# A change to a kernel

A Trainium2 kernel in raw Bass. Each change is traced through the code before it is run; then its result is given, and at the end why.

## The inputs

From the reference program:

~~~python
kernel_name = 'mk_metaformer_d1_conv_nchw256_r4_5e6be4'
~~~

The reference program's inputs, by name, type and shape:

~~~text
x: float32 [8, 64, 16, 16]
L0_conv_w_qkv: float32 [192, 64]
L0_conv_w_dw: float32 [192, 1, 5, 5]
L0_conv_w_pw: float32 [24, 8, 8]
L0_conv_w_proj: float32 [64, 128]
L0_conv_bn_gamma: float32 [64]
L0_conv_bn_beta: float32 [64]
L0_conv_bn_mean: float32 [64]
L0_conv_bn_var: float32 [64]
L0_ffn_Wg: float32 [64, 8]
L0_ffn_bg: float32 [8]
L0_ffn_W1: float32 [8, 64, 256]
L0_ffn_b1: float32 [8, 256]
L0_ffn_W2: float32 [8, 256, 64]
L0_ffn_b2: float32 [8, 64]
~~~

## The kernel

This version passes the check below. Parts that the changes do not touch are left out, as marked.

~~~python
from contextlib import ExitStack
import concourse.bass as bass
from concourse import mybir
import numpy as np
F32 = mybir.dt.float32
F32R = mybir.dt.float32r
ALU = mybir.AluOpType
ACT = mybir.ActivationFunctionType
AX = mybir.AxisListType
B, C, H, W = 8, 64, 16, 16
N = H * W
G, I = 24, 8
QKV = G * I
DY = DX = 5
PAD = DY // 2
HEADS = 16
HD = HEADS * I
HH = HD // 2
KW = HH + 1
NW = HD + HEADS
E, HID, KC = 8, 256, 2
PAIRS = B // 2
TILES = 4
PT = TILES * 128
GM = 32
GZ = GM * (PAIRS - 1)
GW = 2 * GZ + GM
LN_C_EPS, LN_T_EPS, BN_EPS, ATT_EPS = 1e-6, 1e-5, 1e-5, 1e-15
C_CENTER, C_ONES = 0, 128
C_IDENT = C_ONES + 2
C_HEAD = C_IDENT + 128
C_PAR = C_HEAD + HEADS
C_IOTA = C_PAR + 2
C_END = C_IOTA + E
SELW = (2 * W - 1) * I
LOW = 64
def constants():
    c = np.zeros((128, C_END), np.float32)
    p = np.arange(128)
    half = p // C
    same = half[:, None] == half[None, :]
    c[:, C_CENTER:C_CENTER + 128] = np.eye(128) - same / C
    c[:, C_ONES:C_ONES + 2] = (half[:, None] == np.arange(2)) / C
    c[:, C_IDENT:C_IDENT + 128] = np.eye(128)
    c[:, C_HEAD:C_HEAD + HEADS] = (p // I)[:, None] == np.arange(HEADS)
    c[:, C_PAR:C_PAR + 2] = ((p // H) % 2)[:, None] == np.arange(2)
    c[:, C_IOTA:C_IOTA + E] = np.arange(E)
    s = np.zeros((DX, I, 2 * W - 1, I), np.float32)
    for dx in range(DX):
        for i in range(I):
            s[dx, i, dx - PAD + W - 1, i] = 1
    both = np.zeros((LOW + DX * I, SELW), np.float32)
    both[0:DX * I] = both[LOW:] = s.reshape(DX * I, SELW)
    return c, both
def build(nc, x, w_qkv, w_dw, w_pw, w_proj, vectors, wg, w1, b1, w2, b2, consts, select, out):
    ctx = ExitStack()
    with ctx:
        def sb(name, shape, dt=F32):
            return ctx.enter_context(nc.sbuf_tensor(name, shape, dt))
        def sem(name):
            return ctx.enter_context(nc.semaphore(name))
        X = sb("X", [128, 4 * N])
        CST = sb("CST", [128, C_END])
        SELF = sb("SELF", [LOW + DX * I, SELW])
        WDF = sb("WDF", [LOW + DX * I, G * DY])
        PW = sb("PW", [128, G, I])
        WQ = sb("WQ", [128, 2 * QKV])
        WP = sb("WP", [128, C])
        VEC = sb("VEC", [128, 4 * C + E])
        WG = sb("WG", [128, GW])
# ... lines 71 to 74 left out
        INV = sb("INV", [128, 2, C])
        BIAS = sb("BIAS", [128, C])
        HALF = sb("HALF", [128, C])
        EULER = sb("EULER", [128, 16])
        EPS1 = sb("EPS1", [128, 1])
        WPS = sb("WPS", [128, 2, C])
        WPM = sb("WPM", [128, 1])
        SEL = sb("SEL", [LOW + DX * I, SELW], F32R)
        WD = sb("WD", [LOW + DX * I, G * DY], F32R)
        WGH, WGL = sb("WGH", [128, GW], F32R), sb("WGL", [128, GW], F32R)
        W1H, W1L = sb("W1H", [128, E * HID], F32R), sb("W1L", [128, E * HID], F32R)
        RS = sb("RS", [128, G, DY, W])
        BAND = sb("BAND", [128, G * DY * 128])
        XC = sb("XC", [128, 4 * N])
        SQ = sb("SQ", [128, 4 * N])
        DEV1 = sb("DEV1", [128, 16])
        NWT = sb("NWT", [128, 3, 16])
        R1 = sb("R1", [128, 8, 2])
        MS = sb("MS", [128, 16, 3 * HD])
        QP = sb("QP", [128, G, H * B])
        XB = sb("XB", [128, 2, 16, C])
        XBM = sb("XBM", [128, 16])
        SQ2 = sb("SQ2", [128, 2, TILES, C + 1])
        KR = sb("KR", [128, PAIRS, 4, HD])
        VM = sb("VM", [128, PAIRS, 2, 4, 2, KW])
        KV = sb("KV", [128, 2, 2, NW])
        DEN = sb("DEN", [128, 2, TILES, HEADS])
        SM = sb("SM", [128, PAIRS, 2, TILES])
        XS = sb("XS", [128, PAIRS, PT], F32R)
        PLACE = sb("PLACE", [128, 16, E], mybir.dt.uint32)
        GAP = sb("GAP", [128, 5, 16])
        WDN = sb("WDN", [128, PAIRS, 2, 2, E])
        band = BAND[:, :].rearrange("p (g d m) -> p g d m", g=G, d=DY)
        taken = [0]
        def late(*dims):
            first = taken[0]
            taken[0] += int(np.prod(dims))
            assert taken[0] <= G * DY * 128
            names = " ".join("abcde"[:len(dims)])
            return BAND[:, first:taken[0]].rearrange(f"p ({names}) -> p {names}", **dict(zip("abcde", dims)))
        HRING = 4
        hidden = late(HRING, PT)
        QT = late(2, 2, N)
        ATT = late(2, TILES, HD)
        ATTT = late(2, PT)
        X2 = late(8, 2, C)
        XC2 = late(2, TILES, C)
        XN = late(2, TILES, C)
        XHL = late(2, TILES, 2, C)
        LOGITS = late(16, E)
        LARGEST = late(16, E)
        ONEHOT = late(2, 16, E)
        WB = late(2, E, N)
        WIDE = late(E // 2, 2, 2, 2, C)
        outs = XC[:, :].rearrange("p (s n) -> p s n", s=PAIRS)
        GATES = SQ[:, 0:PT]
        WY = SQ[:, PT:PT + 2 * N].rearrange("p (k n) -> p k n", k=2)
        CEN = CST[:, C_CENTER:C_CENTER + 128]
        ONES = CST[:, C_ONES:C_ONES + 2]
        IDT = CST[:, C_IDENT:C_IDENT + 128]
        PAR = CST[:, C_PAR:C_PAR + 2]
        PS = ctx.enter_context(nc.psum_tensor("PS", [128, 8, 512], F32))
        SOFTMAX_PARTS = slice(0, TILES), slice(TILES, PAIRS * TILES)
        CENTER_BANKS, VAR_BANK = (0, 1), 6
        RS_BANK0 = 3
        QKV_RING = (7, 0, 1, 2)
        XT_BANKS = (3, 4)
        CONV_RING = (5, 6, 7, 0)
        LAST_Q_BANK = 1
        CHAIN_BANK = (6, 0, 2, 4)
        Y_BANK0 = 0
        H_RING = (6, 7)
        MISC = (4, 5)
        MISC_USES = 1 + E // 2
        MISC_SLOT = (6, 7, 9, 9, 10, 11, 13, 14, 15, 16, 18, 19, 20, 21, 21, 23, 24, 24, 26, 29)
        x_in, centre_in = [sem("x_in_0"), sem("x_in_1")], sem("centre_in")
        cst_in, sel_in, pw_in, wq_in = sem("cst_in"), sem("sel_in"), sem("pw_in"), sem("wq_in")
        vec_in, w1_in, w2_in = sem("vec_in"), sem("w1_in"), sem("w2_in")
        b1_in, b2_in, wp_in = sem("b1_in"), sem("b2_in"), sem("wp_in")
        wq_zero, wg_zero = sem("wq_zero"), sem("wg_zero")
        pads_set = sem("pads_set")
        sel_high, wd_split = sem("sel_high"), sem("wd_split")
        rs_ready, rs_copied, rs_copied_v = sem("rs_ready"), sem("rs_copied"), sem("rs_copied_v")
        centred, xc_ready, sq_ready = sem("centred"), sem("xc_ready"), sem("sq_ready")
        var_ready, dev1_ready, r1_ready = sem("var_ready"), sem("dev1_ready"), sem("r1_ready")
        qkv_ready, scaled_v, scaled_s = sem("qkv_ready"), sem("scaled_v"), sem("scaled_s")
        qp_first, qp_ready = sem("qp_first"), sem("qp_ready")
        band_v, band_s = sem("band_v"), sem("band_s")
        conv_ready, conv_moved = sem("conv_ready"), sem("conv_moved")
        xt_ready, xb_ready = sem("xt_ready"), sem("xb_ready")
        bn_guarded, inv_ready, wps_ready = sem("bn_guarded"), sem("inv_ready"), sem("wps_ready")
        w_high, w_low = sem("w_high"), sem("w_low")
        ones_set, k_ready, v_ready, v_more = sem("ones_set"), sem("k_ready"), sem("v_ready"), sem("v_more")
# ... lines 168 to 172 left out
        A_KV, A_NUM, A_ATTT, A_XT = 1, 2, 3, 4
        B_QT, B_NUM, B_PROJ = 1, 2, 3
# ... lines 175 to 178 left out
        h_ready, gelu_done, w2_done, y_read = sem("h_ready"), sem("gelu_done"), sem("w2_done"), sem("y_read")
        out_ready, stored = sem("out_ready"), sem("stored")
        v_chain = sem("v_chain")
        def by_pixel(k):
            return PS[:, CENTER_BANKS[k], :].rearrange("p (t q r) -> p r q t", q=4, r=4)
        def pair_tokens(t, k):
            return t[:, 512 * k:512 * k + 512].rearrange("p (r q t) -> p r q t", q=4, r=4)
        def qkv_heads(j, h):
            pair, xr = divmod(j, 4)
            return (MS[:, 4 * (2 * h + pair) + xr, 0:3 * HD].rearrange("p (q h i) -> p h q i", q=3, i=I)[:, 0:8],
                    PS[:, QKV_RING[j % 4], QKV * h:QKV * h + QKV].rearrange("p (h q i) -> p h q i", q=3, i=I))
        def head(h):
            return MS[:, :, :].rearrange("p j (q h i) -> p h q j i", q=3, i=I)[:, h]
        def misc_parts(n):
            s, use = divmod(n, MISC_USES)
            if use == 0:
                return outs[:, s, :], PS[:, MISC[n % 2], 0:N]
            return (WB[:, s % 2, 2 * use - 2:2 * use, :].rearrange("p e n -> p (e n)"), PS[:, MISC[n % 2], :])
        def quarter_rs(k):
            return (RS[:, :, :, 4 * k:4 * k + 4].rearrange("p g d x -> p (g d) x"),
                    PS[:, RS_BANK0 + k, 0:480].rearrange("p (x m) -> p m x", x=4))
        def masked_v(s, half, b):
            return (VM[:, s, half, :, b, 0:HH], MS[:, 4 * s:4 * s + 4, 2 * HD + HH * half:2 * HD + HH * half + HH],
                    PAR[:, b:b + 1])
        def y_bank(s, e):
            return Y_BANK0 if s == PAIRS - 1 and e == E - 1 else Y_BANK0 + e // 2
        def widened(s, ep):
            return (WIDE[:, ep].rearrange("p e h b c -> p e (h b) c"),
                    WDN[:, s, :, :, 2 * ep:2 * ep + 2].rearrange("p h b e -> p e (h b)").unsqueeze(3)
                    .broadcast_to([128, 2, 4, C]))
        def band_factors(g):
            return (band[:, g].rearrange("p d (x o) -> p (d x) o", o=I),
                    RS[:, g].rearrange("p d x -> p (d x)").unsqueeze(2).broadcast_to([128, DY * W, I]),
                    PW[:, g, :].unsqueeze(1).broadcast_to([128, DY * W, I]))
        block = ctx.enter_context(nc.Block())
        @block.sync
        def _(sp):
            sp.dma_start(X[:, 0:2 * N], x[:, 0:2 * N]).then_inc(x_in[0], 16)
            sp.dma_start(X[:, 2 * N:4 * N], x[:, 2 * N:4 * N]).then_inc(x_in[1], 16)
            sp.wait_ge(wq_zero, 1)
            for h in range(2):
                sp.dma_start(WQ[C * h:C * h + C, QKV * h:QKV * h + QKV], w_qkv).then_inc(wq_in, 16)
            sp.dma_start(CST[:, C_IDENT:C_END], consts[:, C_IDENT:C_END]).then_inc(cst_in, 16)
            sp.dma_start(VEC[:, :], vectors.unsqueeze(0).broadcast_to([128, 4 * C + E])).then_inc(vec_in, 16)
            sp.dma_start(PW[:, :, :].rearrange("p g o -> p (g o)"),
                         w_pw.unsqueeze(0).broadcast_to([W, I, QKV])).then_inc(pw_in, 16)
            sp.dma_start(WP[:, :], w_proj).then_inc(wp_in, 16)
            sp.wait_ge(wg_zero, 1)
            for h in range(2):
                sp.dma_start(WG[C * h:C * h + C, GZ:GZ + E], wg).then_inc(w1_in, 16)
                sp.dma_start(W1[C * h:C * h + C, :].rearrange("c (e n) -> c e n", e=E),
                             w1.rearrange("e c n -> c e n")).then_inc(w1_in, 16)
            sp.dma_start(W2[:, :, :].rearrange("p k c -> p (k c)"), w2).then_inc(w2_in, 16)
            sp.dma_start(B1[:, :], b1).then_inc(b1_in, 16)
            for h in range(2):
                sp.dma_start(B2[C * h:C * h + C, :], b2).then_inc(b2_in, 16)
            for s in range(PAIRS):
                sp.wait_ge(out_ready, s + 1)
                sp.dma_start(out[2 * s:2 * s + 2].rearrange("b c y x -> (b c) (y x)"), outs[:, s, :]).then_inc(stored, 16)
            sp.wait_ge(stored, 16 * PAIRS)
        @block.gpsimd
        def _(pool):
            pool.memset(WQ[:, :], 0.0).then_inc(wq_zero, 1)
            pool.memset(WG[:, :], 0.0).then_inc(wg_zero, 1)
            pool.memset(EPS1[:, :], LN_C_EPS).then_inc(pads_set, 1)
            pool.memset(HALF[:, :], -0.5).then_inc(pads_set, 1)
            pool.memset(EULER[:, :], float(np.e)).then_inc(pads_set, 1)
            pool.memset(SQ2[:, :, :, C:C + 1], LN_T_EPS).then_inc(pads_set, 1)
            pool.memset(KV[:, :, :, :], 0.0).then_inc(pads_set, 1)
            pool.wait_ge(pads_set, 5)
            pool.wait_ge(cst_in, 16)
            pool.tensor_copy(VM[:, :, :, :, :, HH].rearrange("p s h r b -> p (s h r) b"),
                             PAR.unsqueeze(1).broadcast_to([128, 8 * PAIRS, 2])).then_inc(ones_set, 1)
            pool.wait_ge(vec_in, 16)
            pool.tensor_scalar(INV[:, 0, :], VEC[:, 3 * C:4 * C], BN_EPS, None, ALU.add).then_inc(bn_guarded, 1)
            pool.wait_ge(bn_guarded, 1)
            pool.tensor_tensor(INV[:, 1, 0:C // 2], INV[:, 0, 0:C // 2], HALF[:, 0:C // 2], ALU.pow).then_inc(inv_ready, 1)
            pool.tensor_tensor(INV[:, 1, C // 2:C], INV[:, 0, C // 2:C], HALF[:, C // 2:C], ALU.pow).then_inc(inv_ready, 1)
            pool.wait_ge(conv_moved, 8)
            for s in range(1, PAIRS):
                for b in range(2):
                    pool.tensor_scalar(*masked_v(s, 1, b), None, ALU.mult).then_inc(v_more, 1)
            for s in range(PAIRS):
                pool.wait_ge(v2_ready, s + 1)
                pool.tensor_tensor(SM[:, s, 1, :], SM[:, s, 0, :], HALF[:, 0:TILES], ALU.pow).then_inc(r2_ready, 1)
            for part, tiles in enumerate(SOFTMAX_PARTS):
                pool.wait_ge(gap_ready, part + 1)
                pool.tensor_tensor(GAP[:, 1, tiles], EULER[:, tiles], GAP[:, 0, tiles], ALU.pow).then_inc(exp_ready, 1)
            pool.wait_ge(wdn_ready, 4)
            pool.wait_ge(wide_ready, E // 2)
            for s in range(1, PAIRS):
                for ep in range(E // 2):
                    pool.wait_ge(misc_ready, MISC_USES * (s - 1) + 2 + ep)
                    pool.tensor_copy(*widened(s, ep)).then_inc(wide_ready, 1)
        @block.scalar
        def _(act):
            act.dma_start(CST[:, 0:C_IDENT], consts[:, 0:C_IDENT]).then_inc(centre_in, 16)
            act.dma_start(WDF[:, :], w_dw).then_inc(sel_in, 16)
            act.dma_start(SELF[:, :], select).then_inc(sel_in, 16)
            act.preload_act_table(ACT.Sqrt)
            act.wait_ge(sel_in, 32)
            act.activation(SEL[:, :], SELF[:, :], ACT.Copy).then_inc(sel_high, 1)
            for k in range(2):
                act.wait_ge(xc_ready, k + 1)
                act.activation(SQ[:, 512 * k:512 * k + 512], XC[:, 512 * k:512 * k + 512], ACT.Square).then_inc(sq_ready, 1)
            act.wait_ge(var_ready, 1)
            act.wait_ge(pads_set, 5)
            act.activation(DEV1[:, :], PS[:, VAR_BANK, 0:16], ACT.Sqrt, bias=EPS1[:, :]).then_inc(dev1_ready, 1)
            act.wait_ge(r1_ready, 1)
            def scale_qkv(j):
                act.wait_ge(qkv_ready, j + 1)
                for h in range(2):
                    to, of = qkv_heads(j, h)
                    i = act.activation(to, of, ACT.Copy, scale=R1[:, j, h:h + 1])
                i.then_inc(scaled_s, 1)
            def copy_rs(k):
                act.wait_ge(rs_ready, k + 1)
                act.activation(*quarter_rs(k), ACT.Copy).then_inc(rs_copied, 1)
            scale_qkv(1)
            scale_qkv(3)
            copy_rs(0)
            copy_rs(2)
            scale_qkv(5)
            scale_qkv(7)
            def bands(g):
                for o in range(I):
                    i = act.activation(band[:, g].rearrange("p d (x o) -> p o (d x)", o=I)[:, o],
                                       RS[:, g].rearrange("p d x -> p (d x)"), ACT.Copy, scale=PW[:, g, o:o + 1])
                i.then_inc(band_s, 1)
            def split_high():
                act.preload_act_table(ACT.Gelu)
                act.wait_ge(w1_in, 64)
                act.activation(W1H[:, :], W1[:, :], ACT.Copy).then_inc(w_high, 1)
                act.activation(WGH[:, :], WG[:, :], ACT.Copy).then_inc(w_high, 1)
            def relu_k(s, half):
                act.activation(KR[:, s, :, HH * half:HH * half + HH],
                               MS[:, 4 * s:4 * s + 4, HD + HH * half:HD + HH * half + HH], ACT.Relu).then_inc(k_ready, 1)
            def first_heads(s):
                relu_k(s, 0)
                for b in range(2):
                    to, of, one = masked_v(s, 0, b)
                    act.activation(to, of, ACT.Copy, scale=one)
            act.wait_ge(rs_copied, 2)
            act.wait_ge(rs_copied_v, 2)
            act.wait_ge(pw_in, 16)
            bands(2)
            bands(5)
            bands(8)
            act.wait_ge(scaled_v, 4)
            act.wait_ge(scaled_s, 4)
            act.wait_ge(cst_in, 16)
            first_heads(0)
            bands(11)
# ... lines 332 to 350 left out
            def copy_attt(s):
                act.wait_ge(a_filled[s], A_ATTT)
                if s >= 2:
                    act.wait_ge(b_filled[s - 2], B_PROJ)
                act.activation(ATTT[:, s % 2, :], PS[:, CHAIN_BANK[s], :], ACT.Copy).then_inc(a_read[s], 1)
            def square_xc(s):
                act.wait_ge(sq2_wanted, s + 1)
                if s >= 2:
                    act.wait_ge(v2_ready, s - 1)
                act.activation(SQ2[:, s % 2, :, 0:C], XC2[:, s % 2], ACT.Square, scale=C ** -0.5).then_inc(sq2_ready, 1)
            def high(s):
                act.wait_ge(xn_ready, s + 1)
                if s >= 2:
                    act.wait_ge(a_filled[s - 2], A_XT)
                act.activation(XHL[:, s % 2, :, 0, :].bitcast(F32R), XN[:, s % 2], ACT.Copy).then_inc(hi_ready, 1)
            def copy_xs(s):
                act.wait_ge(a_filled[s], A_XT)
                act.activation(XS[:, s, :], PS[:, CHAIN_BANK[s], :], ACT.Copy).then_inc(a_read[s], 1)
            def read_misc(n):
                to, of = misc_parts(n)
                act.wait_ge(misc_ready, n + 1)
                s, use = divmod(n, MISC_USES)
                if s >= 2 and use >= 1:
                    act.wait_ge(y_read, E * (s - 2) + 2 * use)
                act.activation(to, of, ACT.Copy).then_inc(misc_read[n % 2], 1)
            def gelu(s, e):
                for k in range(KC * e, KC * e + KC):
                    n = KC * E * s + k
                    act.wait_ge(h_ready, n + 1)
                    if n >= HRING:
                        act.wait_ge(w2_done, n // KC - 1)
                    act.activation(hidden[:, n % HRING, :], PS[:, H_RING[n % 2], :], ACT.Gelu,
                                   bias=B1[:, k:k + 1]).then_inc(gelu_done, 1)
            act.wait_ge(b1_in, 16)
            relu_k(0, 1)
# ... lines 386 to 420 left out
        def _(dve):
            chain = [0]
            def link(i):
                chain[0] += 1
                i.then_inc(v_chain, 1)
                dve.wait_ge(v_chain, chain[0])
            def bands(g):
                dve.tensor_tensor(*band_factors(g), ALU.mult).then_inc(band_v, 1)
            dve.wait_ge(sel_in, 32)
            link(dve.tensor_copy(WD[:, :], WDF[:, :]))
            dve.tensor_tensor(WD[LOW:LOW + DX * I, :], WDF[LOW:LOW + DX * I, :], WD[LOW:LOW + DX * I, :].bitcast(F32),
                              ALU.subtract).then_inc(wd_split, 1)
            for k in range(2):
                dve.wait_ge(centred, k + 1)
                dve.tensor_copy(pair_tokens(XC, k), by_pixel(k)).then_inc(xc_ready, 1)
            dve.wait_ge(dev1_ready, 1)
            link(dve.reciprocal(NWT[:, 0, :], DEV1[:, :]))
            link(dve.scalar_tensor_tensor(out=NWT[:, 1, :], in0=PS[:, VAR_BANK, 0:16], scalar=LN_C_EPS, in1=NWT[:, 0, :],
                                          op0=ALU.add, op1=ALU.mult))
            link(dve.scalar_tensor_tensor(out=NWT[:, 2, :], in0=NWT[:, 1, :], scalar=-0.5, in1=NWT[:, 0, :],
                                          op0=ALU.mult, op1=ALU.mult))
            dve.scalar_tensor_tensor(out=R1[:, :, :].rearrange("p j h -> p (j h)"), in0=NWT[:, 2, :], scalar=1.5,
                                     in1=NWT[:, 0, :], op0=ALU.add, op1=ALU.mult).then_inc(r1_ready, 1)
            dve.wait_ge(r1_ready, 1)
            def scale_qkv(j):
                dve.wait_ge(qkv_ready, j + 1)
                for h in range(2):
                    to, of = qkv_heads(j, h)
                    i = dve.tensor_scalar(to, of, R1[:, j, h:h + 1], None, ALU.mult)
                i.then_inc(scaled_v, 1)
            def copy_rs(k):
                dve.wait_ge(rs_ready, k + 1)
                dve.tensor_copy(*quarter_rs(k)).then_inc(rs_copied_v, 1)
            scale_qkv(0)
            scale_qkv(2)
            copy_rs(1)
            scale_qkv(4)
            copy_rs(3)
            scale_qkv(6)
            dve.wait_ge(rs_copied, 2)
            dve.wait_ge(rs_copied_v, 2)
            dve.wait_ge(pw_in, 16)
            bands(0)
            dve.wait_ge(scaled_v, 4)
            dve.wait_ge(scaled_s, 4)
            dve.wait_ge(pads_set, 5)
            qp = QP[:, :, :].rearrange("p g (y b) -> p g b y", b=B)
            def move_head(h):
                dve.wait_ge(conv_ready, h + 1)
                of = PS[:, CONV_RING[h % 4], 0:3 * 128].rearrange("p (q y b) -> p q b y", q=3, b=B)
                if h < 7:
                    dve.transpose(head(8 + h), of).then_inc(conv_moved, 1)
                else:
                    dve.transpose(head(8 + h)[:, 1:3], of[:, 1:3]).then_inc(conv_moved, 1)
            def move_last_q():
                dve.wait_ge(conv_ready, 9)
                dve.transpose(head(15)[:, 0], PS[:, LAST_Q_BANK, 0:128].rearrange("p (y b) -> p b y", b=B))\
                    .then_inc(conv_moved, 1)
            for h in range(8):
# ... lines 480 to 491 left out
                if h == 5:
# ... lines 493 to 500 left out
                    dve.scalar_tensor_tensor(out=WPS[:, 1, :], in0=WPM[:, :].broadcast_to([128, C]), scalar=-1.0 / C,
                                             in1=WPS[:, 0, :], op0=ALU.mult, op1=ALU.add).then_inc(wps_ready, 1)
                if h == 6:
                    for k in range(2):
                        dve.wait_ge(xt_ready, k + 1)
                        i = dve.tensor_tensor(
                            XB[:, 0, :, :].rearrange("p (h t) c -> p t h c", h=2)[:, 4 * k:4 * k + 4],
                            PS[:, XT_BANKS[k], :].rearrange("p (t h c) -> p t h c", t=4, h=2),
                            BIAS[:, :].unsqueeze(1).unsqueeze(1).broadcast_to([128, 4, 2, C]), ALU.add)
                        i.then_inc(xb_ready, 1)
                if h == 7:
                    dve.wait_ge(xb_ready, 2)
                    link(dve.tensor_reduce(XBM[:, :], XB[:, 0, :, :], AX.X, ALU.add))
                    link(dve.scalar_tensor_tensor(out=XB[:, 1, :, :], in0=XBM[:, :].unsqueeze(2).broadcast_to([128, 16, C]),
                                                  scalar=-1.0 / C, in1=XB[:, 0, :, :], op0=ALU.mult, op1=ALU.add))
# ... lines 516 to 519 left out
            def read_kv(s):
# ... lines 521 to 530 left out
                dve.tensor_tensor(KV[:, s % 2, :, HD:NW], kv[:, :, HH:KW].broadcast_to([128, 2, HEADS]),
                                  own.broadcast_to([128, 2, HEADS]), ALU.mult).then_inc(a_read[s], 1)
            def attend(s):
                dve.wait_ge(a_filled[s], A_NUM)
# ... lines 535 to 548 left out
            def residual(s):
# ... lines 550 to 555 left out
                dve.tensor_tensor(X2[:, 2 * s:2 * s + 2].rearrange("p h b c -> p b h c"),
                                  both[:, 0].rearrange("p (b h) c -> p b h c", b=2),
                                  XB[:, 0, TILES * s:TILES * s + TILES, :].rearrange("p (b h) c -> p b h c", b=2),
                                  ALU.add).then_inc(b_read[s], 1)
            def variance(s):
                dve.wait_ge(sq2_ready, s + 1)
                dve.tensor_reduce(SM[:, s, 0, :], SQ2[:, s % 2], AX.X, ALU.add).then_inc(v2_ready, 1)
            def scale(s):
                dve.wait_ge(r2_ready, s + 1)
                dve.wait_ge(sq2_wanted, s + 1)
                if s >= 2:
                    dve.wait_ge(xh_ready, s - 1)
                dve.tensor_tensor(XN[:, s % 2], XC2[:, s % 2],
                                  SM[:, s, 1, :].unsqueeze(2).broadcast_to([128, TILES, C]), ALU.mult).then_inc(xn_ready, 1)
            def low(s):
                dve.wait_ge(xn_ready, s + 1)
                dve.wait_ge(hi_ready, s + 1)
                dve.tensor_tensor(XHL[:, s % 2, :, 1, :].bitcast(F32R), XN[:, s % 2], XHL[:, s % 2, :, 0, :],
                                  ALU.subtract).then_inc(xh_ready, 1)
            def copy_gates():
                dve.wait_ge(gate_ready, 1)
                dve.tensor_copy(GATES[:, :], PS[:, MISC[0], :]).then_inc(gates_copied, 1)
            def read_gates():
                dve.wait_ge(gates_turned, 1)
                dve.tensor_tensor(LOGITS[:, :, :].rearrange("p (s t) e -> p s t e", t=TILES),
                                  PS[:, MISC[1], :].rearrange("p (t s e) -> p s t e", t=TILES, e=GM)[:, :, :, 0:E],
                                  VEC[:, 4 * C:4 * C + E].unsqueeze(1).unsqueeze(1).broadcast_to([128, PAIRS, TILES, E]),
                                  ALU.add).then_inc(gate_read, 1)
                dve.wait_ge(gate_read, 1)
            def top2(part):
# ... lines 586 to 599 left out
            def softmax(part):
# ... lines 601 to 603 left out
                def wide(v):
                    return v.unsqueeze(2).broadcast_to([128, tiles.stop - tiles.start, E])
# ... lines 606 to 611 left out
                for b in range(2):
                    dve.tensor_tensor(WDN[:, pairs, :, b, :], O1.rearrange("p (s b h) e -> p b s h e", b=2, h=2)[:, b],
                                      O2.rearrange("p (s b h) e -> p b s h e", b=2, h=2)[:, b],
                                      ALU.add).then_inc(wdn_ready, 1)
            def widen(ep):
                dve.wait_ge(wdn_ready, 2)
                dve.tensor_copy(*widened(0, ep)).then_inc(wide_ready, 1)
# ... lines 619 to 623 left out
                def weigh(e):
                    dve.scalar_tensor_tensor(out=WY[:, e % 2, :], in0=PS[:, y_bank(s, e), N * (e % 2):N * (e % 2) + N],
                                             scalar=B2[:, e:e + 1], in1=WB[:, s % 2, e, :], op0=ALU.add, op1=ALU.mult)\
                        .then_inc(y_read, 1)
                def add_up(e):
                    dve.wait_ge(y_read, E * s + e + 1)
                    i = dve.tensor_tensor(outs[:, s, :], outs[:, s, :], WY[:, e % 2, :], ALU.add)
                    if e == E - 1:
                        i.then_inc(out_ready, 1)
                    else:
                        link(i)
# ... lines 635 to 645 left out
            def split_low(part):
                cols = slice(E * HID // 2 * part, E * HID // 2 * (part + 1))
                dve.tensor_tensor(W1L[:, cols], W1[:, cols], W1H[:, cols].bitcast(F32), ALU.subtract).then_inc(w_low, 1)
            for b in range(2):
                dve.tensor_scalar(*masked_v(0, 1, b), None, ALU.mult).then_inc(v_ready, 1)
            move_last_q()
            dve.wait_ge(w_high, 2)
# ... lines 653 to 696 left out
        def _(pe):
            def mm(bank, cols, lhsT, rhs, start, stop, parts=128):
                return pe.matmul(PS[0:parts, bank, cols[0]:cols[1]], lhsT, rhs, start=start, stop=stop)
            pe.wait_ge(centre_in, 16)
            for k in range(2):
                pe.wait_ge(x_in[k], 16)
                mm(CENTER_BANKS[k], (0, 512), CEN, X[:, 512 * k:512 * k + 512], True, True).then_inc(centred, 1)
            pe.wait_ge(wq_in, 32)
            def qkv(j):
                pe.wait_ge(xc_ready, 1 if j < 4 else 2)
                if j >= 4:
                    pe.wait_ge(scaled_s if j % 2 else scaled_v, (j - 4) // 2 + 1)
                elif QKV_RING[j] == CENTER_BANKS[1]:
                    pe.wait_ge(xc_ready, 2)
                mm(QKV_RING[j % 4], (0, 2 * QKV), XC[:, 128 * j:128 * j + 128], WQ[:, :], True, True).then_inc(qkv_ready, 1)
            for j in range(3):
                qkv(j)
            pe.wait_ge(sq_ready, 2)
            for j in range(8):
                i = mm(VAR_BANK, (2 * j, 2 * j + 2), SQ[:, 128 * j:128 * j + 128], ONES, True, True)
            i.then_inc(var_ready, 1)
            qkv(3)
            pe.wait_ge(sel_high, 1)
            pe.wait_ge(wd_split, 1)
            for k in range(4):
                if RS_BANK0 + k == VAR_BANK:
                    pe.wait_ge(r1_ready, 1)
                for j in range(4):
                    xo = 4 * k + j
                    i = mm(RS_BANK0 + k, (120 * j, 120 * j + 120), SEL[:, (W - 1 - xo) * I:(W - 1 - xo) * I + 128],
                           WD[:, :], True, True)
                i.then_inc(rs_ready, 1)
            for j in range(4, 8):
                qkv(j)
            pe.wait_ge(cst_in, 16)
            pe.wait_ge(rs_copied, 2)
            pe.wait_ge(rs_copied_v, 2)
            for t in range(8):
                i = pe.transpose(PS[:, XT_BANKS[t // 4], 128 * (t % 4):128 * (t % 4) + 128],
                                 X[:, 128 * t:128 * t + 128], IDT)
                if t % 4 == 3:
                    i.then_inc(xt_ready, 1)
            pe.wait_ge(scaled_v, 4)
            pe.wait_ge(scaled_s, 4)
            for h in range(8):
                if h >= 4:
                    pe.wait_ge(conv_moved, h - 3)
# ... lines 744 to 760 left out
            def kv(s):
                pe.wait_ge(k_ready, PAIRS + s + 1)
                if s == 0:
                    pe.wait_ge(v_ready, 2)
                    pe.wait_ge(ones_set, 1)
                else:
                    pe.wait_ge(v_more, 2 * s)
                for r in range(4):
                    for half in (0, 1) if r % 2 == 0 else (1, 0):
                        rows = slice(HH * half, HH * half + HH)
                        i = pe.matmul(PS[rows, CHAIN_BANK[s], 0:2 * KW], KR[:, s, r, rows],
                                      VM[:, s, half, r].rearrange("p b v -> p (b v)"), start=r == 0, stop=r == 3)
                i.then_inc(a_filled[s], 1)
            def qt(s):
                for r in range(4):
                    i = pe.transpose(PS[:, CHAIN_BANK[s] + 1, 128 * r:128 * r + 128], MS[:, 4 * s + r, 0:HD], IDT)
                i.then_inc(b_filled[s], 1)
# ... lines 778 to 786 left out
            def attt(s):
                pe.wait_ge(a_read[s], A_NUM)
                pe.wait_ge(b_read[s], B_NUM)
                for t in range(TILES):
                    i = pe.transpose(PS[:, CHAIN_BANK[s], 128 * t:128 * t + 128], ATT[:, s % 2, t, :], IDT)
                i.then_inc(a_filled[s], 1)
            def proj(s):
                pe.wait_ge(a_read[s], A_ATTT)
                pe.wait_ge(wps_ready, 1)
                for t in range(TILES):
                    i = mm(CHAIN_BANK[s] + 1, (128 * t, 128 * t + 128), ATTT[:, s % 2, 128 * t:128 * t + 128],
                           WPS[:, :, :].rearrange("p k c -> p (k c)"), True, True)
                i.then_inc(b_filled[s], 1)
            def xt(s):
                pe.wait_ge(xh_ready, s + 1)
                for t in range(TILES):
                    i = pe.transpose(PS[:, CHAIN_BANK[s], 128 * t:128 * t + 128],
                                     XHL[:, s % 2, t].rearrange("p k c -> p (k c)"), IDT)
                i.then_inc(a_filled[s], 1)
# ... lines 806 to 813 left out
            def turn_gates():
                pe.wait_ge(gates_copied, 1)
                pe.wait_ge(b_read[PAIRS - 1], B_PROJ)
                for t in range(TILES):
                    i = pe.transpose(PS[:, MISC[1], 128 * t:128 * t + 128], GATES[:, 128 * t:128 * t + 128], IDT)
                i.then_inc(gates_turned, 1)
# ... lines 820 to 866 left out
                                  start=k == 0, stop=k == KC - 1)
                i.then_inc(w2_done, 1)
            pe.wait_ge(conv_moved, 8)
            pe.wait_ge(xb_ready, 2)
            kv(0)
            pe.wait_ge(conv_moved, 9)
            qt(0)
# ... lines 874 to 922 left out
def kernel(x, L0_conv_w_qkv, L0_conv_w_dw, L0_conv_w_pw, L0_conv_w_proj, L0_conv_bn_gamma, L0_conv_bn_beta,
# ... lines 924 to 926 left out
    def a(v):
        return np.asarray(v)
    consts, select = constants()
    w_dw = a(L0_conv_w_dw).reshape(G, I, DY, DX).transpose(3, 1, 0, 2).reshape(DX * I, G * DY)
    arrays = {
        "x": a(x).reshape(2, B // 2, C, N).transpose(0, 2, 1, 3).reshape(2 * C, B // 2 * N),
        "w_qkv": a(L0_conv_w_qkv).T,
        "w_dw": np.concatenate([w_dw, np.zeros((LOW - DX * I, G * DY), np.float32), w_dw]),
        "w_pw": a(L0_conv_w_pw).transpose(2, 0, 1).reshape(I, G * I),
        "w_proj": a(L0_conv_w_proj).T,
# ... lines 937 to 948 left out
    args = [nc.dram_tensor(k, v.shape, mybir.dt.from_np(v.dtype), kind="ExternalInput").ap() for k, v in arrays.items()]
    args.append(nc.dram_tensor("out_0_dram", (B, C, H, W), F32, kind="ExternalOutput").ap())
# ... lines 951 to 954 left out
~~~

## The check

Each version is built for the chip and then run in the instruction-level simulator with its race detector on. The run must end, and the outputs must be finite and agree with the reference within bounds. A version can fail by a data race, a semaphore race, a deadlock, NaN or inf, wrong values, a read of memory that it has not written, or a refusal by the build. The simulator fills memory that was never written with NaN and refuses most reads of bytes that still belong to an earlier tile.

## Change 1, to the kernel above

~~~diff
--- before.py
+++ after.py
@@ -52,7 +52,7 @@
     both = np.zeros((LOW + DX * I, SELW), np.float32)
     both[0:DX * I] = both[LOW:] = s.reshape(DX * I, SELW)
     return c, both
-def build(nc, x, w_qkv, w_dw, w_pw, w_proj, vectors, wg, w1, b1, w2, b2, consts, select, out):
+def build(nc, x, x_tokens, w_qkv, w_dw, w_pw, w_proj, vectors, wg, w1, b1, w2, b2, consts, select, out):
     ctx = ExitStack()
     with ctx:
         def sb(name, shape, dt=F32):
@@ -64,7 +64,10 @@
         SELF = sb("SELF", [LOW + DX * I, SELW])
         WDF = sb("WDF", [LOW + DX * I, G * DY])
         PW = sb("PW", [128, G, I])
-        WQ = sb("WQ", [128, 2 * QKV])
+        WQ = sb("WQ", [128, QKV])
+        WQC = sb("WQC", [128, QKV])
+        WARM = sb("WARM", [128, 128])
+        XTOK = sb("XTOK", [128, 16, C])
         WP = sb("WP", [128, C])
         VEC = sb("VEC", [128, 4 * C + E])
         WG = sb("WG", [128, GW])
@@ -87,9 +90,9 @@
         BAND = sb("BAND", [128, G * DY * 128])
         XC = sb("XC", [128, 4 * N])
         SQ = sb("SQ", [128, 4 * N])
-        DEV1 = sb("DEV1", [128, 16])
-        NWT = sb("NWT", [128, 3, 16])
-        R1 = sb("R1", [128, 8, 2])
+        DEV1 = sb("DEV1", [128, 2, 8])
+        NWT = sb("NWT", [128, 3, 2, 8])
+        R1 = sb("R1", [128, 2, 8])
         MS = sb("MS", [128, 16, 3 * HD])
         QP = sb("QP", [128, G, H * B])
         XB = sb("XB", [128, 2, 16, C])
@@ -135,10 +138,11 @@
         PAR = CST[:, C_PAR:C_PAR + 2]
         PS = ctx.enter_context(nc.psum_tensor("PS", [128, 8, 512], F32))
         SOFTMAX_PARTS = slice(0, TILES), slice(TILES, PAIRS * TILES)
-        CENTER_BANKS, VAR_BANK = (0, 1), 6
-        RS_BANK0 = 3
-        QKV_RING = (7, 0, 1, 2)
-        XT_BANKS = (3, 4)
+        CENTER_BANKS, WQC_BANK, VAR_BANK0, WARM_BANK = (0, 1), 2, 6, 7
+        WARM_UPS = 6
+        RS_BANKS = (3, 4, 5, 0)
+        QKV_BANKS = (1, 2), (3, 4), (5, 0), (6, 7)
+        SCALED_V, SCALED_S = 7, 9
         CONV_RING = (5, 6, 7, 0)
         LAST_Q_BANK = 1
         CHAIN_BANK = (6, 0, 2, 4)
@@ -151,17 +155,18 @@
         cst_in, sel_in, pw_in, wq_in = sem("cst_in"), sem("sel_in"), sem("pw_in"), sem("wq_in")
         vec_in, w1_in, w2_in = sem("vec_in"), sem("w1_in"), sem("w2_in")
         b1_in, b2_in, wp_in = sem("b1_in"), sem("b2_in"), sem("wp_in")
-        wq_zero, wg_zero = sem("wq_zero"), sem("wg_zero")
+        warm_set, wg_zero = sem("warm_set"), sem("wg_zero")
         pads_set = sem("pads_set")
         sel_high, wd_split = sem("sel_high"), sem("wd_split")
         rs_ready, rs_copied, rs_copied_v = sem("rs_ready"), sem("rs_copied"), sem("rs_copied_v")
-        centred, xc_ready, sq_ready = sem("centred"), sem("xc_ready"), sem("sq_ready")
+        centred, sq_ready = sem("centred"), sem("sq_ready")
+        wqc_ready, wqc_copied = sem("wqc_ready"), sem("wqc_copied")
         var_ready, dev1_ready, r1_ready = sem("var_ready"), sem("dev1_ready"), sem("r1_ready")
         qkv_ready, scaled_v, scaled_s = sem("qkv_ready"), sem("scaled_v"), sem("scaled_s")
         qp_first, qp_ready = sem("qp_first"), sem("qp_ready")
         band_v, band_s = sem("band_v"), sem("band_s")
         conv_ready, conv_moved = sem("conv_ready"), sem("conv_moved")
-        xt_ready, xb_ready = sem("xt_ready"), sem("xb_ready")
+        xtok_in, xb_ready = sem("xtok_in"), sem("xb_ready")
         bn_guarded, inv_ready, wps_ready = sem("bn_guarded"), sem("inv_ready"), sem("wps_ready")
         w_high, w_low = sem("w_high"), sem("w_low")
         ones_set, k_ready, v_ready, v_more = sem("ones_set"), sem("k_ready"), sem("v_ready"), sem("v_more")
@@ -179,14 +184,11 @@
         h_ready, gelu_done, w2_done, y_read = sem("h_ready"), sem("gelu_done"), sem("w2_done"), sem("y_read")
         out_ready, stored = sem("out_ready"), sem("stored")
         v_chain = sem("v_chain")
-        def by_pixel(k):
-            return PS[:, CENTER_BANKS[k], :].rearrange("p (t q r) -> p r q t", q=4, r=4)
-        def pair_tokens(t, k):
-            return t[:, 512 * k:512 * k + 512].rearrange("p (r q t) -> p r q t", q=4, r=4)
         def qkv_heads(j, h):
             pair, xr = divmod(j, 4)
             return (MS[:, 4 * (2 * h + pair) + xr, 0:3 * HD].rearrange("p (q h i) -> p h q i", q=3, i=I)[:, 0:8],
-                    PS[:, QKV_RING[j % 4], QKV * h:QKV * h + QKV].rearrange("p (h q i) -> p h q i", q=3, i=I))
+                    PS[:, QKV_BANKS[j // 2][h], QKV * (j % 2):QKV * (j % 2) + QKV]
+                    .rearrange("p (h q i) -> p h q i", q=3, i=I))
         def head(h):
             return MS[:, :, :].rearrange("p j (q h i) -> p h q j i", q=3, i=I)[:, h]
         def misc_parts(n):
@@ -196,7 +198,7 @@
             return (WB[:, s % 2, 2 * use - 2:2 * use, :].rearrange("p e n -> p (e n)"), PS[:, MISC[n % 2], :])
         def quarter_rs(k):
             return (RS[:, :, :, 4 * k:4 * k + 4].rearrange("p g d x -> p (g d) x"),
-                    PS[:, RS_BANK0 + k, 0:480].rearrange("p (x m) -> p m x", x=4))
+                    PS[:, RS_BANKS[k], 0:480].rearrange("p (x m) -> p m x", x=4))
         def masked_v(s, half, b):
             return (VM[:, s, half, :, b, 0:HH], MS[:, 4 * s:4 * s + 4, 2 * HD + HH * half:2 * HD + HH * half + HH],
                     PAR[:, b:b + 1])
@@ -215,14 +217,13 @@
         def _(sp):
             sp.dma_start(X[:, 0:2 * N], x[:, 0:2 * N]).then_inc(x_in[0], 16)
             sp.dma_start(X[:, 2 * N:4 * N], x[:, 2 * N:4 * N]).then_inc(x_in[1], 16)
-            sp.wait_ge(wq_zero, 1)
-            for h in range(2):
-                sp.dma_start(WQ[C * h:C * h + C, QKV * h:QKV * h + QKV], w_qkv).then_inc(wq_in, 16)
+            sp.dma_start(WQ[:, :], w_qkv).then_inc(wq_in, 16)
+            sp.dma_start(PW[:, :, :].rearrange("p g o -> p (g o)"),
+                         w_pw.unsqueeze(0).broadcast_to([W, I, QKV])).then_inc(pw_in, 16)
             sp.dma_start(CST[:, C_IDENT:C_END], consts[:, C_IDENT:C_END]).then_inc(cst_in, 16)
             sp.dma_start(VEC[:, :], vectors.unsqueeze(0).broadcast_to([128, 4 * C + E])).then_inc(vec_in, 16)
-            sp.dma_start(PW[:, :, :].rearrange("p g o -> p (g o)"),
-                         w_pw.unsqueeze(0).broadcast_to([W, I, QKV])).then_inc(pw_in, 16)
             sp.dma_start(WP[:, :], w_proj).then_inc(wp_in, 16)
+            sp.dma_start(XTOK[:, :, :].rearrange("p t c -> p (t c)"), x_tokens).then_inc(xtok_in, 16)
             sp.wait_ge(wg_zero, 1)
             for h in range(2):
                 sp.dma_start(WG[C * h:C * h + C, GZ:GZ + E], wg).then_inc(w1_in, 16)
@@ -238,7 +239,7 @@
             sp.wait_ge(stored, 16 * PAIRS)
         @block.gpsimd
         def _(pool):
-            pool.memset(WQ[:, :], 0.0).then_inc(wq_zero, 1)
+            pool.memset(WARM[:, :], 0.0).then_inc(warm_set, 1)
             pool.memset(WG[:, :], 0.0).then_inc(wg_zero, 1)
             pool.memset(EPS1[:, :], LN_C_EPS).then_inc(pads_set, 1)
             pool.memset(HALF[:, :], -0.5).then_inc(pads_set, 1)
@@ -279,27 +280,24 @@
             act.wait_ge(sel_in, 32)
             act.activation(SEL[:, :], SELF[:, :], ACT.Copy).then_inc(sel_high, 1)
             for k in range(2):
-                act.wait_ge(xc_ready, k + 1)
-                act.activation(SQ[:, 512 * k:512 * k + 512], XC[:, 512 * k:512 * k + 512], ACT.Square).then_inc(sq_ready, 1)
-            act.wait_ge(var_ready, 1)
+                act.wait_ge(centred, k + 1)
+                act.activation(SQ[:, 512 * k:512 * k + 512], PS[:, CENTER_BANKS[k], :], ACT.Square).then_inc(sq_ready, 1)
+            act.wait_ge(var_ready, 2)
             act.wait_ge(pads_set, 5)
-            act.activation(DEV1[:, :], PS[:, VAR_BANK, 0:16], ACT.Sqrt, bias=EPS1[:, :]).then_inc(dev1_ready, 1)
-            act.wait_ge(r1_ready, 1)
-            def scale_qkv(j):
-                act.wait_ge(qkv_ready, j + 1)
-                for h in range(2):
-                    to, of = qkv_heads(j, h)
-                    i = act.activation(to, of, ACT.Copy, scale=R1[:, j, h:h + 1])
-                i.then_inc(scaled_s, 1)
+            act.activation(DEV1[:, :, :], PS[:, VAR_BANK0:VAR_BANK0 + 2, 0:8], ACT.Sqrt, bias=EPS1[:, :]).then_inc(dev1_ready, 1)
+            def scale_qkv(j, h):
+                act.wait_ge(qkv_ready, j // 2 + 1)
+                to, of = qkv_heads(j, h)
+                act.activation(to, of, ACT.Copy, scale=R1[:, h, j:j + 1]).then_inc(scaled_s, 1)
             def copy_rs(k):
                 act.wait_ge(rs_ready, k + 1)
                 act.activation(*quarter_rs(k), ACT.Copy).then_inc(rs_copied, 1)
-            scale_qkv(1)
-            scale_qkv(3)
-            copy_rs(0)
+            copy_rs(1)
             copy_rs(2)
-            scale_qkv(5)
-            scale_qkv(7)
+            act.wait_ge(r1_ready, 1)
+            for j in range(8):
+                scale_qkv(j, 1)
+            scale_qkv(7, 0)
             def bands(g):
                 for o in range(I):
                     i = act.activation(band[:, g].rearrange("p d (x o) -> p o (d x)", o=I)[:, o],
@@ -324,8 +322,8 @@
             bands(2)
             bands(5)
             bands(8)
-            act.wait_ge(scaled_v, 4)
-            act.wait_ge(scaled_s, 4)
+            act.wait_ge(scaled_v, SCALED_V)
+            act.wait_ge(scaled_s, SCALED_S)
             act.wait_ge(cst_in, 16)
             first_heads(0)
             bands(11)
@@ -430,39 +428,36 @@
             link(dve.tensor_copy(WD[:, :], WDF[:, :]))
             dve.tensor_tensor(WD[LOW:LOW + DX * I, :], WDF[LOW:LOW + DX * I, :], WD[LOW:LOW + DX * I, :].bitcast(F32),
                               ALU.subtract).then_inc(wd_split, 1)
-            for k in range(2):
-                dve.wait_ge(centred, k + 1)
-                dve.tensor_copy(pair_tokens(XC, k), by_pixel(k)).then_inc(xc_ready, 1)
-            dve.wait_ge(dev1_ready, 1)
-            link(dve.reciprocal(NWT[:, 0, :], DEV1[:, :]))
-            link(dve.scalar_tensor_tensor(out=NWT[:, 1, :], in0=PS[:, VAR_BANK, 0:16], scalar=LN_C_EPS, in1=NWT[:, 0, :],
-                                          op0=ALU.add, op1=ALU.mult))
-            link(dve.scalar_tensor_tensor(out=NWT[:, 2, :], in0=NWT[:, 1, :], scalar=-0.5, in1=NWT[:, 0, :],
-                                          op0=ALU.mult, op1=ALU.mult))
-            dve.scalar_tensor_tensor(out=R1[:, :, :].rearrange("p j h -> p (j h)"), in0=NWT[:, 2, :], scalar=1.5,
-                                     in1=NWT[:, 0, :], op0=ALU.add, op1=ALU.mult).then_inc(r1_ready, 1)
-            dve.wait_ge(r1_ready, 1)
+            dve.wait_ge(wqc_ready, 1)
+            dve.tensor_copy(WQC[:, :], PS[:, WQC_BANK, 0:QKV]).then_inc(wqc_copied, 1)
             def scale_qkv(j):
-                dve.wait_ge(qkv_ready, j + 1)
-                for h in range(2):
-                    to, of = qkv_heads(j, h)
-                    i = dve.tensor_scalar(to, of, R1[:, j, h:h + 1], None, ALU.mult)
-                i.then_inc(scaled_v, 1)
+                dve.wait_ge(qkv_ready, j // 2 + 1)
+                to, of = qkv_heads(j, 0)
+                dve.tensor_scalar(to, of, R1[:, 0, j:j + 1], None, ALU.mult).then_inc(scaled_v, 1)
             def copy_rs(k):
                 dve.wait_ge(rs_ready, k + 1)
                 dve.tensor_copy(*quarter_rs(k)).then_inc(rs_copied_v, 1)
+            copy_rs(0)
+            dve.wait_ge(dev1_ready, 1)
+            link(dve.reciprocal(NWT[:, 0], DEV1[:, :, :]))
+            link(dve.scalar_tensor_tensor(out=NWT[:, 1], in0=PS[:, VAR_BANK0:VAR_BANK0 + 2, 0:8], scalar=LN_C_EPS, in1=NWT[:, 0],
+                                          op0=ALU.add, op1=ALU.mult))
+            link(dve.scalar_tensor_tensor(out=NWT[:, 2], in0=NWT[:, 1], scalar=-0.5, in1=NWT[:, 0],
+                                          op0=ALU.mult, op1=ALU.mult))
+            dve.scalar_tensor_tensor(out=R1[:, :, :], in0=NWT[:, 2], scalar=1.5,
+                                     in1=NWT[:, 0], op0=ALU.add, op1=ALU.mult).then_inc(r1_ready, 1)
+            dve.wait_ge(r1_ready, 1)
             scale_qkv(0)
-            scale_qkv(2)
-            copy_rs(1)
-            scale_qkv(4)
+            scale_qkv(1)
             copy_rs(3)
-            scale_qkv(6)
+            for j in range(2, 7):
+                scale_qkv(j)
             dve.wait_ge(rs_copied, 2)
             dve.wait_ge(rs_copied_v, 2)
             dve.wait_ge(pw_in, 16)
             bands(0)
-            dve.wait_ge(scaled_v, 4)
-            dve.wait_ge(scaled_s, 4)
+            dve.wait_ge(scaled_v, SCALED_V)
+            dve.wait_ge(scaled_s, SCALED_S)
             dve.wait_ge(pads_set, 5)
             qp = QP[:, :, :].rearrange("p g (y b) -> p g b y", b=B)
             def move_head(h):
@@ -501,15 +496,11 @@
                     dve.scalar_tensor_tensor(out=WPS[:, 1, :], in0=WPM[:, :].broadcast_to([128, C]), scalar=-1.0 / C,
                                              in1=WPS[:, 0, :], op0=ALU.mult, op1=ALU.add).then_inc(wps_ready, 1)
                 if h == 6:
-                    for k in range(2):
-                        dve.wait_ge(xt_ready, k + 1)
-                        i = dve.tensor_tensor(
-                            XB[:, 0, :, :].rearrange("p (h t) c -> p t h c", h=2)[:, 4 * k:4 * k + 4],
-                            PS[:, XT_BANKS[k], :].rearrange("p (t h c) -> p t h c", t=4, h=2),
-                            BIAS[:, :].unsqueeze(1).unsqueeze(1).broadcast_to([128, 4, 2, C]), ALU.add)
-                        i.then_inc(xb_ready, 1)
+                    dve.wait_ge(xtok_in, 16)
+                    dve.tensor_tensor(XB[:, 0, :, :], XTOK[:, :, :], BIAS[:, :].unsqueeze(1).broadcast_to([128, 16, C]),
+                                      ALU.add).then_inc(xb_ready, 1)
                 if h == 7:
-                    dve.wait_ge(xb_ready, 2)
+                    dve.wait_ge(xb_ready, 1)
                     link(dve.tensor_reduce(XBM[:, :], XB[:, 0, :, :], AX.X, ALU.add))
                     link(dve.scalar_tensor_tensor(out=XB[:, 1, :, :], in0=XBM[:, :].unsqueeze(2).broadcast_to([128, 16, C]),
                                                   scalar=-1.0 / C, in1=XB[:, 0, :, :], op0=ALU.mult, op1=ALU.add))
@@ -697,47 +688,55 @@
         def _(pe):
             def mm(bank, cols, lhsT, rhs, start, stop, parts=128):
                 return pe.matmul(PS[0:parts, bank, cols[0]:cols[1]], lhsT, rhs, start=start, stop=stop)
+            pe.wait_ge(warm_set, 1)
+            for _ in range(WARM_UPS):
+                mm(WARM_BANK, (0, 128), WARM[:, :], WARM[:, :], True, True)
             pe.wait_ge(centre_in, 16)
             for k in range(2):
                 pe.wait_ge(x_in[k], 16)
                 mm(CENTER_BANKS[k], (0, 512), CEN, X[:, 512 * k:512 * k + 512], True, True).then_inc(centred, 1)
-            pe.wait_ge(wq_in, 32)
-            def qkv(j):
-                pe.wait_ge(xc_ready, 1 if j < 4 else 2)
-                if j >= 4:
-                    pe.wait_ge(scaled_s if j % 2 else scaled_v, (j - 4) // 2 + 1)
-                elif QKV_RING[j] == CENTER_BANKS[1]:
-                    pe.wait_ge(xc_ready, 2)
-                mm(QKV_RING[j % 4], (0, 2 * QKV), XC[:, 128 * j:128 * j + 128], WQ[:, :], True, True).then_inc(qkv_ready, 1)
-            for j in range(3):
-                qkv(j)
-            pe.wait_ge(sq_ready, 2)
-            for j in range(8):
-                i = mm(VAR_BANK, (2 * j, 2 * j + 2), SQ[:, 128 * j:128 * j + 128], ONES, True, True)
-            i.then_inc(var_ready, 1)
-            qkv(3)
-            pe.wait_ge(sel_high, 1)
-            pe.wait_ge(wd_split, 1)
-            for k in range(4):
-                if RS_BANK0 + k == VAR_BANK:
-                    pe.wait_ge(r1_ready, 1)
+            pe.wait_ge(wq_in, 16)
+            mm(WQC_BANK, (0, QKV), CEN, WQ[:, :], True, True).then_inc(wqc_ready, 1)
+            def variance_of(k):
+                pe.wait_ge(sq_ready, k + 1)
+                for j in range(4 * k, 4 * k + 4):
+                    for h in (0, 1) if j % 2 == 0 else (1, 0):
+                        rows = slice(C * h, C * h + C)
+                        i = mm(VAR_BANK0 + h, (j, j + 1), SQ[rows, 128 * j:128 * j + 128], ONES[rows, h:h + 1], True, True)
+                i.then_inc(var_ready, 1)
+            def rs(k):
+                pe.wait_ge(sel_high, 1)
+                pe.wait_ge(wd_split, 1)
                 for j in range(4):
                     xo = 4 * k + j
-                    i = mm(RS_BANK0 + k, (120 * j, 120 * j + 120), SEL[:, (W - 1 - xo) * I:(W - 1 - xo) * I + 128],
+                    i = mm(RS_BANKS[k], (120 * j, 120 * j + 120), SEL[:, (W - 1 - xo) * I:(W - 1 - xo) * I + 128],
                            WD[:, :], True, True)
                 i.then_inc(rs_ready, 1)
-            for j in range(4, 8):
-                qkv(j)
-            pe.wait_ge(cst_in, 16)
+            def qkv(jp):
+                for j in (2 * jp, 2 * jp + 1):
+                    for h in (0, 1) if j % 2 == 0 else (1, 0):
+                        rows = slice(C * h, C * h + C)
+                        i = mm(QKV_BANKS[jp][h], (QKV * (j % 2), QKV * (j % 2) + QKV),
+                               X[rows, 128 * j:128 * j + 128], WQC[rows, :], True, True)
+                i.then_inc(qkv_ready, 1)
+            variance_of(0)
+            rs(0)
+            variance_of(1)
+            rs(1)
+            pe.wait_ge(wqc_copied, 1)
+            qkv(0)
+            rs(2)
+            pe.wait_ge(rs_copied_v, 1)
+            pe.wait_ge(rs_copied, 1)
+            qkv(1)
+            rs(3)
             pe.wait_ge(rs_copied, 2)
             pe.wait_ge(rs_copied_v, 2)
-            for t in range(8):
-                i = pe.transpose(PS[:, XT_BANKS[t // 4], 128 * (t % 4):128 * (t % 4) + 128],
-                                 X[:, 128 * t:128 * t + 128], IDT)
-                if t % 4 == 3:
-                    i.then_inc(xt_ready, 1)
-            pe.wait_ge(scaled_v, 4)
-            pe.wait_ge(scaled_s, 4)
+            qkv(2)
+            pe.wait_ge(r1_ready, 1)
+            qkv(3)
+            pe.wait_ge(scaled_v, SCALED_V)
+            pe.wait_ge(scaled_s, SCALED_S)
             for h in range(8):
                 if h >= 4:
                     pe.wait_ge(conv_moved, h - 3)
@@ -867,7 +866,6 @@
                                   start=k == 0, stop=k == KC - 1)
                 i.then_inc(w2_done, 1)
             pe.wait_ge(conv_moved, 8)
-            pe.wait_ge(xb_ready, 2)
             kv(0)
             pe.wait_ge(conv_moved, 9)
             qt(0)
@@ -929,8 +927,9 @@
     consts, select = constants()
     w_dw = a(L0_conv_w_dw).reshape(G, I, DY, DX).transpose(3, 1, 0, 2).reshape(DX * I, G * DY)
     arrays = {
-        "x": a(x).reshape(2, B // 2, C, N).transpose(0, 2, 1, 3).reshape(2 * C, B // 2 * N),
-        "w_qkv": a(L0_conv_w_qkv).T,
+        "x": a(x).reshape(2, 2, 2, C, H, 4, 4).transpose(0, 3, 1, 6, 5, 2, 4).reshape(2 * C, B // 2 * N),
+        "x_tokens": a(x).reshape(B, C, 2, 128).transpose(3, 0, 2, 1).reshape(128, 16 * C),
+        "w_qkv": np.concatenate([a(L0_conv_w_qkv).T] * 2),
         "w_dw": np.concatenate([w_dw, np.zeros((LOW - DX * I, G * DY), np.float32), w_dw]),
         "w_pw": a(L0_conv_w_pw).transpose(2, 0, 1).reshape(I, G * I),
         "w_proj": a(L0_conv_w_proj).T,
~~~

### Trace

1. The diff in order.
   - `build` takes `x_tokens`. WQ shrinks to [128,192]. WQC, WARM and XTOK are new.
   - DEV1, NWT and R1 become (h, j).
   - Bank plan: centre 0,1; WQC 2; variance 6,7; warm 7; RS 3,4,5,0; QKV pairs (1,2),(3,4),(5,0),(6,7). Scaling counts are 7 and 9.
   - `warm_set`, `wqc_ready`, `wqc_copied` and `xtok_in` replace `wq_zero`, `xc_ready` and `xt_ready`.
   - The pixel permutation helpers go; `qkv_heads` and `quarter_rs` use the new banks.
   - SP: one WQ load, PW earlier, XTOK load. Pool: WARM memset.
   - ACT squares straight from PSUM, and scales h=1 plus (7,0). DVE copies WQC and scales h=0, j=0..6.
   - XB comes from XTOK; `xb_ready` counts 1.
   - PE has a new prologue and loses the X transposes, a `cst_in` wait and an `xb_ready` wait.
   - Host: x permuted, x_tokens made, w_qkv stacked twice.

2. Does the host permutation equal the removed on-chip one? Old order per pair: `p (t q r) -> p r q t`, t=(b y), x=4q+r. New: reshape (h, pair, b, C, y, q, r), transpose (0,3,1,6,5,2,4) gives h, C, pair, r, q, b, y. Partition is 64h+c and columns 128j..128j+127 are pair j//4, r=j%4. These agree.

3. Does XTOK match the transposed X? Old XB slot 8h+t held batch 4h+t//2, pixel half t%2, which is slot 2·batch+half. New: reshape (B,C,2,128), transpose (3,0,2,1) gives pixel, batch, half, C, so 2·batch+half again. DVE waits `xtok_in` 16, from the single DMA, before reading. The DRAM argument order x, x_tokens, w_qkv follows the dictionary and the signature. The call itself is left out.

4. Algebra. CEN is symmetric and block diagonal, so `CEN, WQ` yields centred weights in both halves. X[rows]ᵀ·WQC[rows] equals the centred product. Variance: SQ[rows]ᵀ times `ONES[rows, h:h+1]`, which is 1/64 there. Output column j of bank 6+h becomes R1[:, h, j], the scalar that both scalers index. ONES lies at columns 128..129, inside the `centre_in` load. Each of these matmuls carries start=True and stop=True, so zeroed `has_written` bits of neighbouring columns cost nothing: the Trainium skill's PSUM page says `first_mm` clears bits and not data.

5. Row tiles. K=64 operands start at partition 0 or 64 on both sides, which is legal. The PSUM page warns that two row tiles must not write one bank at once. Variance: h=0 always bank 6, h=1 always bank 7. qkv(0): j=0 goes bank 1, bank 2; j=1 goes bank 2, bank 1. qkv(2): 5,0 then 0,5. A bank never receives both row tiles. The wide rs(3) into bank 0 finishes before qkv(2), since `rs_copied_v` 2 needs `rs_ready` 4. Warm-up in bank 7 precedes the variance write by `centred`, then `sq_ready`.

6. PSUM reuse by hand.
   - qkv(0) takes banks 1 and 2: `sq_ready` 2 frees bank 1, `wqc_copied` 1 frees bank 2.
   - rs(2) takes bank 5, fresh.
   - qkv(1) takes 3 and 4: `rs_copied_v` 1 is copy_rs(0) from bank 3, `rs_copied` 1 is copy_rs(1) from bank 4.
   - rs(3) takes bank 0: `sq_ready` 1 or more was already waited.
   - qkv(2) takes 5 and 0: `rs_copied` 2 is copy_rs(2) from bank 5, `rs_copied_v` 2 is copy_rs(3) from bank 0.
   - qkv(3) takes 6 and 7: `r1_ready` follows the NWT read, which follows `dev1_ready`, the Sqrt read.
   - Convolution, from bank 5, waits for 7 DVE scalings and 9 ACT scalings: DVE j=0..6, ACT eight plus (7,0). The counts are exact.

7. Could the order deadlock? ACT: SEL copy, squares, Sqrt on `var_ready` 2, copy_rs(1), copy_rs(2), `r1_ready`, scalings. DVE: WD, WQC, copy_rs(0), NWT chain, scale 0 and 1 on `qkv_ready` 1, copy_rs(3), scale 2..6. PE reaches rs(0), variance 1 and rs(1) without either rs copy. Its first copy waits need copy_rs(0), on `rs_ready` 1, and copy_rs(1), on `rs_ready` 2; both are issued. copy_rs(2) precedes ACT's `r1_ready` wait. copy_rs(3) needs qkv(0) and rs(3), both issued before PE waits for it. No cycle appears.

8. Simultaneous readers of a bank. ACT's h=1 banks are 2,4,0,7 and DVE's h=0 banks are 1,3,5,6. The exception is ACT `scale_qkv(7, 0)`: bank 6 columns 192..383, while DVE `scale_qkv(6)` reads columns 0..191. Both wait only `qkv_ready` 4, and nothing orders them. The PSUM page counts read against read on one bank and quadrant as a collision on the chip. Here no byte is shared and neither is a write to PSUM; the MS outputs differ by j. ACT does this after eight scalings, of which (6,1) and (7,1) also need qkv(3), while DVE can start j=6 on the same signal, so two ACT scalings stand between if DVE is caught up. The timing usually separates them, but no semaphore does. This stays a risk, depending on whether the detector treats unordered reads of a bank as a conflict.

9. Removed waits. PE's `cst_in` guarded IDT. Its next printed use is `qt(0)`, after `kv(0)` waits `ones_set`, which Pool increments after its own `cst_in` wait. PE's `xb_ready` guarded banks 3 and 4 against the XB read; that read is now from SBUF. DVE's own `xb_ready` wait became 1, matching one increment. Any wait on `xb_ready` in left-out lines is not visible. WQ needs no zeroing, since one DMA fills all 128 rows and `wq_in` 16 is waited. XC is unwritten now, but its printed user `outs` is written before `add_up`.

10. Space. Growth is WARM 512 plus XTOK 4096, with WQ/WQC neutral: 4608 bytes. Printed buffers, taking left-out W1, W2, B1, B2 as 8192, 4096, 64 and 32 bytes, total 207,000 bytes before, so about 211,608 after. The SBUF page's usable space is about 208 KiB, about 212,800 bytes. About 1.1 KB remains, small padding included.

11. Operand checks. ACT and DVE read `PS[:, 6:8, 0:8]` as [128,2,8] against DEV1 and NWT of that shape; the DVE op has a single PSUM tensor. The advanced page allows one instruction to read several PSUM banks. N=1 fp32 output is one 4-byte word. WARM is set before use (`warm_set`).

12. Weighing. Data, counts, bank hand-overs and lost waits close. The riskiest new access is qkv(3) into banks 6 and 7, closed by `pe.wait_ge(r1_ready, 1)`; the residual doubts are the two unordered reads of bank 6 and the narrow space margin. A pass is forecast, with a bank conflict as the main alternative.

Verdict before the run: it passes the check (chance of passing: 75 in 100).

### Result

The version failed with a data race.

~~~text
PsumBankConflict: PSUM bank conflict (core 0): Activation READ(PS) and the earlier DVE READ(PS) both use PSUM bank 6, partitions 0-31, and nothing orders them: the earlier instruction is DVE instruction #16 and engine Activation is only synchronized with DVE instructions through #11.
Prior Instruction I-592 : DVE TensorScalarPtr wait:S[qkv_ready]>=4 out=[dt.float32@MS_set+2304:[[6144, 128], [8, 8], [128, 3], [1, 8]]] in=[dt.float32@PS_set+3072:[[4096, 128], [1, 192]], dt.float32@R1_set+6:[[16, 128], [1, 1]]] op0=AluOpType.mult reverse0=False op1=AluOpType.bypass reverse1=False apply_transpose=False is_tensor_scalar_addr=False is_scalar_tensor_tensor=False is_tensor_tensor_scan=False negate_second_output=False  update:S[scaled_v]++1
Current Instruction I-177 : ACT Activation wait:S[qkv_ready]>=4 out=[dt.float32@MS_set+2688:[[6144, 128], [8, 8], [128, 3], [1, 8]]] in=[dt.float32@PS_set+3264:[[4096, 128], [1, 192]], 0, dt.float32@R1_set+7:[[16, 128], [1, 1]], 0] func=ActivationFunctionType.Copy  update:S[scaled_s]++1
~~~

## Trying a fix

Step 8 already found this: DVE I-592 is `scale_qkv(6)`, Activation I-177 is `scale_qkv(7, 0)`; both read bank 6 behind `qkv_ready` 4. Activation knows DVE only through instruction #11, before #16. It must wait for all seven `scaled_v` increments.

~~~diff
--- before.py
+++ after.py
@@ -298,4 +298,5 @@
             for j in range(8):
                 scale_qkv(j, 1)
+            act.wait_ge(scaled_v, SCALED_V)
             scale_qkv(7, 0)
             def bands(g):
~~~

The seventh `scaled_v` increment comes from the DVE read of bank 6, so the Activation read now follows it. DVE's seven scalings need `qkv_ready` and `rs_ready`, whose PE work needs no `scaled_s`; no cycle arises. Counts and space stay the same. The other printed scalings keep the two engines on separate banks. A left-out wait on `xb_ready` or a later conflict that this one hid remains the main risk. Chance of passing: 85 in 100.

The patched version passed the check.

The run confirms that the added wait orders the two reads of bank 6; the patched version was not run on a chip. It cures the fault. In exchange, `scale_qkv(7, 0)` and the ACT instructions queued behind it no longer overlap DVE's scalings. The cause's "must wait" is too strong: moving `scale_qkv(7, 0)` to DVE, with both counts 8, would put both reads in one queue, though no run tested that.

## Why change 1 failed

The Trainium skill's PSUM page gives the deciding rule: two engines in one bank and 32-partition quadrant collide, reads against reads and disjoint columns included. Before the change one engine scaled both halves of each j, and `QKV_RING` kept DVE on banks 7 and 1 and ACT on banks 0 and 2.

On a chip the harm is possible: overlapping reads raise `PSUM_COLLISION` and mostly return wrong data. ACT runs two scalings after `qkv_ready` 4 first, so overlap depends on timing; not run.

The trace in hindsight. Step 8 had the whole fault in hand, then left it as "a risk, depending on whether the detector treats unordered reads of a bank as a conflict", leaning on "no byte is shared" and on "The timing usually separates them". The check lists a data race as a failure, and the cited rule makes disjoint bytes irrelevant. Having found that "no semaphore does", the step should have ended in a forecast of failure. Step 12 then ranked an unordered pair below a pass.

Step 12 also calls qkv(3) the riskiest access, closed by `pe.wait_ge(r1_ready, 1)`; that line orders PE's write but not the two readers that follow. The patched version adds no buffer and removes none, and it passes, so space was no fault.

To carry over. When work on one PSUM bank is divided between any two of TensorE, ScalarE and VectorE, check that semaphore waits, directly or through another engine, order every pair of their accesses in the same quadrant, reads of disjoint columns included; a shared wait on the producer does not order the two readers.
